# A change to a kernel

A Trainium2 kernel in raw Bass. Each change is traced through the code before it is run; then its result is given, and at the end why.

## The reference

~~~python
import numpy as np
import jax
import jax.numpy as jnp
def _softmax(x, axis=-1):
    return jax.nn.softmax(x, axis=axis)
def _gelu(x):
    return jax.nn.gelu(x, approximate=True)
def _silu(x):
    return jax.nn.silu(x)
def _sigmoid(x):
    return jax.nn.sigmoid(x)
def _layernorm(x, axis=-1, eps=1e-05):
    m = jnp.mean(x, axis=axis, keepdims=True)
    v = jnp.var(x, axis=axis, keepdims=True)
    return (x - m) / jnp.sqrt(v + eps)
def _scatter_add(tgt, idx, src, axis=0):
    return tgt.at[idx].add(src)
def _segment_sum(src, seg, n):
    return jax.ops.segment_sum(src, seg, n)
kernel_name = 'mk_gnn_preln_d1_gnn_r8_884bc8'
def setup_inputs(seed: int=0):
    np.random.seed(seed)
    _w = jnp.asarray
    def _rec_inputs():
        import jax
        import jax.numpy as jnp
        _gk = jax.random.key(seed)
        x = -0.000202 + 1 * jax.random.normal(jax.random.fold_in(_gk, 1), (12500, 128), jnp.float32)
        src = jax.random.randint(jax.random.fold_in(_gk, 2), (400000,), 0, 12500, jnp.int32)
        dst = jnp.minimum((12500 * jax.random.uniform(jax.random.fold_in(_gk, 3), (400000,)) ** 2.0).astype(jnp.int32), 99999)
        _o = jnp.argsort(dst, stable=True)
        src = src[_o]
        dst = dst[_o]
        edge_attr_32 = 0.000196303 + 1.00016 * jax.random.normal(jax.random.fold_in(_gk, 13), (400000, 32), jnp.float32)
        edge_weight1 = jax.random.uniform(jax.random.fold_in(_gk, 14), (400000, 1), jnp.float32, 0.0, 1)
        node_vec1 = jax.random.uniform(jax.random.fold_in(_gk, 15), (12500, 1), jnp.float32, 0.0, 1)
        return (x, src, dst, edge_attr_32, edge_weight1, node_vec1)
    x, src, dst, edge_attr_32, edge_weight1, node_vec1 = _rec_inputs()
    def _L0_gnn_setup():
        import jax, jax.numpy as jnp
        import numpy as np
        N, E = (6250, 100000)
        C, A_ALL, RAD_IN, FC1, FC2 = (128, 256, 32, 64, 64)
        H, AH, VH = (8, 16, 16)
        def _radial_mlp(x, w1, b1, w2, b2, w3, b3):
            x = jax.nn.silu(x @ w1 + b1)
            x = jax.nn.silu(x @ w2 + b2)
            return x @ w3 + b3
        def _smooth_leaky_relu(x, a=0.2):
            return 0.5 * (1.0 + a) * x + 0.5 * (1.0 - a) * x * (2.0 * jax.nn.sigmoid(x) - 1.0)
        def _segment_softmax(scores, seg, num_segments):
            m = jax.ops.segment_max(scores, seg, num_segments=num_segments)
            m = jnp.where(jnp.isfinite(m), m, 0.0)
            e = jnp.exp(scores - m[seg])
            s = jax.ops.segment_sum(e, seg, num_segments=num_segments)
            return e / (s[seg] + 1e-16)
        key = jax.random.key(seed)
        ks = jax.random.split(key, 16)
        def g(k, shape):
            scale = 1.0 / np.sqrt(shape[0])
            return jax.random.normal(k, shape, dtype=jnp.float32) * scale
        return {'node_input': jax.random.normal(ks[0], (N, C), dtype=jnp.float32), 'node_attr': jnp.ones((N, 1), jnp.float32), 'edge_attr': jax.random.uniform(ks[1], (E, 1), dtype=jnp.float32), 'edge_scalars': jax.random.normal(ks[2], (E, RAD_IN), dtype=jnp.float32), 'edge_src': jax.random.randint(ks[3], (E,), 0, N, dtype=jnp.int32), 'edge_dst': jax.random.randint(ks[4], (E,), 0, N, dtype=jnp.int32), 'batch': jnp.zeros((N,), jnp.int32), 'w_src': g(ks[5], (C, C)), 'b_src': jnp.zeros((C,), jnp.float32), 'w_dst': g(ks[6], (C, C)), 'fc_w1': g(ks[7], (RAD_IN, FC1)), 'fc_b1': jnp.zeros((FC1,), jnp.float32), 'fc_w2': g(ks[8], (FC1, FC2)), 'fc_b2': jnp.zeros((FC2,), jnp.float32), 'fc_w3': g(ks[9], (FC2, C)), 'fc_b3': jnp.zeros((C,), jnp.float32), 'w_sep': g(ks[10], (C, A_ALL)), 'b_sep': jnp.zeros((A_ALL,), jnp.float32), 'alpha_dot': jax.random.normal(ks[11], (1, H, AH), dtype=jnp.float32) * np.sqrt(2.0 / (H * AH)), 'w_proj': g(ks[12], (H * VH, C)), 'b_proj': jnp.zeros((C,), jnp.float32)}
    _L0_gnn_all = _L0_gnn_setup()
    _L0_gnn_in = {k: v for k, v in _L0_gnn_all.items() if k in ('w_src', 'b_src', 'w_dst', 'fc_w1', 'fc_b1', 'fc_w2', 'fc_b2', 'fc_w3', 'fc_b3', 'w_sep', 'b_sep', 'alpha_dot', 'w_proj', 'b_proj')}
    del _L0_gnn_all
    return {'x': x, 'src': src, 'dst': dst, 'edge_attr_32': edge_attr_32, 'edge_weight1': edge_weight1, 'node_vec1': node_vec1, 'L0_gnn_w_src': _L0_gnn_in['w_src'], 'L0_gnn_b_src': _L0_gnn_in['b_src'], 'L0_gnn_w_dst': _L0_gnn_in['w_dst'], 'L0_gnn_fc_w1': _L0_gnn_in['fc_w1'], 'L0_gnn_fc_b1': _L0_gnn_in['fc_b1'], 'L0_gnn_fc_w2': _L0_gnn_in['fc_w2'], 'L0_gnn_fc_b2': _L0_gnn_in['fc_b2'], 'L0_gnn_fc_w3': _L0_gnn_in['fc_w3'], 'L0_gnn_fc_b3': _L0_gnn_in['fc_b3'], 'L0_gnn_w_sep': _L0_gnn_in['w_sep'], 'L0_gnn_b_sep': _L0_gnn_in['b_sep'], 'L0_gnn_alpha_dot': _L0_gnn_in['alpha_dot'], 'L0_gnn_w_proj': _L0_gnn_in['w_proj'], 'L0_gnn_b_proj': _L0_gnn_in['b_proj']}
def reference(x, src, dst, edge_attr_32, edge_weight1, node_vec1, L0_gnn_w_src, L0_gnn_b_src, L0_gnn_w_dst, L0_gnn_fc_w1, L0_gnn_fc_b1, L0_gnn_fc_w2, L0_gnn_fc_b2, L0_gnn_fc_w3, L0_gnn_fc_b3, L0_gnn_w_sep, L0_gnn_b_sep, L0_gnn_alpha_dot, L0_gnn_w_proj, L0_gnn_b_proj):
    import jax
    import jax.numpy as jnp
    def _L0_gnn_ref(node_input, node_attr, edge_attr, edge_scalars, edge_src, edge_dst, batch, w_src, b_src, w_dst, fc_w1, fc_b1, fc_w2, fc_b2, fc_w3, fc_b3, w_sep, b_sep, alpha_dot, w_proj, b_proj):
        import jax, jax.numpy as jnp
        import numpy as np
        N, E = (6250, 100000)
        C, A_ALL, RAD_IN, FC1, FC2 = (128, 256, 32, 64, 64)
        H, AH, VH = (8, 16, 16)
        def _radial_mlp(x, w1, b1, w2, b2, w3, b3):
            x = jax.nn.silu(x @ w1 + b1)
            x = jax.nn.silu(x @ w2 + b2)
            return x @ w3 + b3
        def _smooth_leaky_relu(x, a=0.2):
            return 0.5 * (1.0 + a) * x + 0.5 * (1.0 - a) * x * (2.0 * jax.nn.sigmoid(x) - 1.0)
        def _segment_softmax(scores, seg, num_segments):
            m = jax.ops.segment_max(scores, seg, num_segments=num_segments)
            m = jnp.where(jnp.isfinite(m), m, 0.0)
            e = jnp.exp(scores - m[seg])
            s = jax.ops.segment_sum(e, seg, num_segments=num_segments)
            return e / (s[seg] + 1e-16)
        n_nodes = node_input.shape[0]
        n_edges = edge_src.shape[0]
        msg_src = node_input @ w_src + b_src
        msg_dst = node_input @ w_dst
        message = msg_src[edge_src] + msg_dst[edge_dst]
        rad_w = _radial_mlp(edge_scalars, fc_w1, fc_b1, fc_w2, fc_b2, fc_w3, fc_b3)
        message = message * edge_attr * rad_w
        message = message @ w_sep + b_sep
        msg_h = message.reshape(n_edges, H, AH + VH)
        alpha = _smooth_leaky_relu(msg_h[:, :, :AH])
        value = msg_h[:, :, AH:]
        score = jnp.einsum('ehk,ahk->eh', alpha, alpha_dot)
        att = _segment_softmax(score, edge_dst, n_nodes)[..., None]
        out = jax.ops.segment_sum(value * att, edge_dst, num_segments=n_nodes)
        out = out.reshape(n_nodes, H * VH)
        return out @ w_proj + b_proj
    batch0 = jnp.zeros((12500,), jnp.int32)
    h = jnp.maximum(_layernorm(x, axis=-1), 0.0)
    x = x + _L0_gnn_ref(h, node_vec1, edge_weight1, edge_attr_32, src, dst, batch0, L0_gnn_w_src, L0_gnn_b_src, L0_gnn_w_dst, L0_gnn_fc_w1, L0_gnn_fc_b1, L0_gnn_fc_w2, L0_gnn_fc_b2, L0_gnn_fc_w3, L0_gnn_fc_b3, L0_gnn_w_sep, L0_gnn_b_sep, L0_gnn_alpha_dot, L0_gnn_w_proj, L0_gnn_b_proj)
    return x
_drawn_inputs = setup_inputs
def setup_inputs(seed=0):
    import zlib
    import numpy as np
    out = dict(_drawn_inputs(seed))
    spreads = {'L0_gnn_b_src': (0.0, 0.8),
     'L0_gnn_fc_b1': (0.0, 0.8),
     'L0_gnn_fc_b2': (0.0, 0.304),
     'L0_gnn_fc_b3': (0.0, 0.1),
     'L0_gnn_b_sep': (0.0, 0.1),
     'L0_gnn_b_proj': (0.0, 0.1)}
    factors = {'L0_gnn_alpha_dot': 8.0}
    for name, (base, spread) in spreads.items():
        noise = np.random.default_rng([zlib.crc32(name.encode()), seed]).standard_normal(out[name].shape)
        drawn = base * np.exp(spread * noise) if base else spread * noise
        out[name] = jnp.asarray(drawn.astype(out[name].dtype))
    for name, factor in factors.items():
        out[name] = (out[name] * factor).astype(out[name].dtype)
    return out
~~~

## The kernel

This version passes the check below. Parts that the changes do not touch are left out, as marked.

~~~python
import concourse.bass as bass
from concourse import mybir
from contextlib import ExitStack
P = 128
N, E, C = 12500, 400000, 128
RAD, FC = 32, 64
# ... lines 7 to 12 stand in the diff
G = 16
LAG = 30
NI = -(-(NT + NB - 1) // (2 * G)) * 2 * G
NTILE = NI // 2
NG = NTILE // G
TPAD = NI - NB + 1
EPAD = TPAD * CE
NK = NI // P
STEP = 2 ** (G - 1)
# ... lines 22 to 24 left out
AW = H * HV
# ... lines 26 to 31 left out
NQ = -(-EPAD // TE)
def need(eng, sem, count):
    if isinstance(count, int) and count <= 0:
        return
    eng.wait_ge(sem, count)
# ... lines 37 to 49 left out
def gnn_kernel(nc, x, src, dst, edge_attr, edge_weight, w_src, b_src, w_dst, fc_w1, fc_b1, fc_w2, fc_b2,
# ... lines 51 to 55 left out
    def sb(name, shape, dt=f32):
        return ctx.enter_context(nc.sbuf_tensor(name, shape, dt))
    def dram(name, shape, dt=f32):
        return nc.dram_tensor(name, shape, dt, kind="Internal").ap()
    def column(v):
        return v.rearrange("(p a) -> p a", a=1)
    def spread(v, n):
        return bass.AP(tensor=v.tensor, offset=v.offset, ap=[[0, n], [1, v.shape[0]]])
    def flat(v):
        return v.rearrange("t e -> (t e)")
    msg_src = dram("msg_src", (NB * P, C))
    msg_dst = dram("msg_dst", (NB, P, PARTS * C))
    src_s = dram("src_s", (TPAD, CE), i32)
    dst_s = dram("dst_s", (TPAD, CE))
    ea_s = dram("ea_s", (TPAD, CE))
    records_by_low = dram("records_by_low", (E, RW))
    attrs_by_low = dram("attrs_by_low", (E, RAD))
# ... lines 73 to 80 stand in the diff
    row_pens = dram("row_pens", (NG, 2 * G))
    sums = dram("sums", (NI, P, AW))
    with ctx:
        ident = sb("ident", [P, P])
        iota_row = sb("iota_row", [P, P])
        first_node = sb("first_node", [P, 1])
        row_number = sb("row_number", [P, 1])
        keep = sb("keep", [P, NI])
        rel_tab = sb("rel_tab", [P, 2 * NI])
        steer = sb("steer", [1, NI // G], i32)
# ... lines 91 to 101 left out
        b3 = sb("b3", [P, 1])
# ... lines 103 to 114 left out
        rad_ps = ctx.enter_context(nc.psum_tensor("rad_ps", [P, 2, 512], f32))
# ... lines 116 to 129 left out
        with ExitStack() as part, nc.Block() as block:
            def tb(name, shape, dt=f32):
                return part.enter_context(nc.sbuf_tensor(name, shape, dt))
            def ts(name):
                return part.enter_context(nc.semaphore(name))
# ... lines 135 to 204 left out
        with ExitStack() as part, nc.Block() as block:
            def tb(name, shape, dt=f32):
                return part.enter_context(nc.sbuf_tensor(name, shape, dt))
            def ts(name):
                return part.enter_context(nc.semaphore(name))
# ... lines 210 to 242 left out
            def _(sp):
                flag = sp.value_load(unsorted[0:1, 0:1], min_val=0, max_val=1)
                with sp.If(flag == 1):
                    sp.wait_ge(s_est, 96)
                    for n, moving, n_digit, n_ops, free, loaded, vec, prod, (scat, go) in loops:
                        with sp.Fori(0, NS) as t:
# ... lines 249 to 253 left out
                            else:
                                sp.dma_start(keys[:, :, :], subtiles(records_by_low)[bass.ds(t, 1)].rearrange("o p s f -> p (o s) f")).then_inc(loaded, 16)
                            if moving:
                                rows = subtiles(edge_attr if n == 0 else attrs_by_low)
                                sp.dma_start(moved[:, :, :], rows[bass.ds(t, 1)].rearrange("o p s f -> p (o s) f")).then_inc(loaded, 16)
                    sp.wait_ge(s_c2, 2)
                    sp.dma_start(attrs[E:NQ * TE, :].rearrange("(p j) f -> p (j f)", p=P), no_rows[:, :]).then_inc(s_ain, 16)
                    sp.wait_ge(s_ain, 16)
                    sp.wait_ge(s_sorted, 1)
                    with sp.Fori(0, NQ) as t:
# ... lines 264 to 267 left out
                        sp.dma_start(attr_t_sorted[bass.ds(2 * t, 2)].rearrange("c f e -> (c f) e"), rows_t[:, :]).then_inc(s_ast, 16)
# ... lines 269 to 273 left out
            def _(pool):
                flag = pool.value_load(unsorted[0:1, 0:1], min_val=0, max_val=1)
                with pool.If(flag == 1):
# ... lines 277 to 280 left out
                    for n, moving, n_digit, n_ops, free, loaded, vec, prod, (scat, go) in loops:
                        if not moving:
                            continue
                        with pool.Fori(0, NS) as t:
                            for s in range(SS):
                                pool.wait_ge(vec, (t * SS + s + 1) * n_ops)
                                pool.sem_inc(go, 1)
                                at = bass.IndirectOffsetOnAxis(ap=where[:, s:s + 1], axis=0)
                                if n == 0:
                                    pool.indirect_dma_start(records_by_low[0:E], at, keys[:, s], None).then_inc(scat[0], 16)
                                    pool.indirect_dma_start(attrs_by_low[0:E], at, moved[:, s], None).then_inc(scat[1], 16)
                                else:
# ... lines 293 to 295 left out
                                    pool.indirect_dma_start(attrs[0:E], at, moved[:, s], None).then_inc(scat[3], 16)
# ... lines 297 to 303 left out
            def _(dve):
                flag = dve.value_load(unsorted[0:1, 0:1], min_val=0, max_val=1)
                with dve.If(flag == 1):
# ... lines 307 to 312 left out
                    for n, moving, n_digit, n_ops, free, loaded, vec, prod, (scat, go) in loops:
# ... lines 314 to 316 left out
                        else:
                            dve.tensor_tensor_scan(place[:, :], ones[:, :], total[:, :], 0.0, ALU.mult, ALU.add).then_inc(s_base, 1)
# ... lines 319 to 367 left out
        with ExitStack() as part, nc.Block() as block:
            def tb(name, shape, dt=f32):
                return part.enter_context(nc.sbuf_tensor(name, shape, dt))
            def ts(name):
                return part.enter_context(nc.semaphore(name))
# ... lines 373 to 405 left out
            ea_g = tb("ea_g", [P, 2, CE])
# ... lines 407 to 413 left out
            rel_b = tb("rel_b", [P, 2, CE], bf16)
# ... lines 415 to 431 left out
            s_out = [ts(f"rows_stored{u}") for u in range(2)]
# ... lines 433 to 437 left out
            wpieces = [(a, min(a + 512, NI)) for a in range(0, NI, 512)]
# ... lines 439 to 443 left out
            def _(sp):
# ... lines 445 to 452 left out
                loads.append((b3[:, :], column(fc_b3)))
# ... lines 454 to 461 left out
                def store_nodes(b):
                    sp.wait_ge(s_src, b + 1)
                    sp.dma_start(msg_src[P * b:P * (b + 1), :], src_out[:, b % S]).then_inc(s_nst[b % S], 16)
                    sp.wait_ge(s_p1, b + 1)
                    sp.dma_start(msg_dst[b], dst_parts[:, b % S].rearrange("p n c -> p (n c)").bitcast(f32)).then_inc(s_nst[b % S], 16)
                def store_rows(k):
# ... lines 468 to 478 stand in the diff
                for b in range(NB):
                    store_nodes(b)
                    k = prepass_at(b, 9)
                    if k is not None:
                        store_rows(k)
# ... lines 484 to 486 left out
                    if b == NB - 2:
                        sp.wait_ge(s_line, 16)
                        sp.wait_ge(s_word, 3)
                        sp.dma_start(lines[:, :, 0:NI], per_item.unsqueeze(0)).then_inc(s_line, 16)
                sp.dma_start(pen_rows[NI:NI + 1, :], pen[0:1, 0]).then_inc(s_out[0], 16)
# ... lines 492 to 494 left out
                sp.wait_ge(s_out[0], 80 * ((NK + 1) // 2) + 16)
                sp.wait_ge(s_out[1], 80 * (NK // 2))
# ... lines 497 to 499 left out
            def _(pool):
                pool.iota(iota_w[:, :], [[1, NI]], base=0, channel_multiplier=0,
# ... lines 502 to 504 left out
                def gather_rows(k):
# ... lines 506 to 512 left out
                    at = bass.IndirectOffsetOnAxis(ap=chunk_c[:, k:k + 1], axis=0)
                    pool.indirect_dma_start(drow[:, u, 1:CE + 1], None, dst_s, at).then_inc(s_dg[u], 16)
                    pool.indirect_dma_start(drow[:, u, 0:1], None, flat(dst_s).rearrange("(e a) -> e a", a=1),
                                            bass.IndirectOffsetOnAxis(ap=prev_c[:, k:k + 1], axis=0)).then_inc(s_dg[u], 16)
                    pool.indirect_dma_start(src_g[:, u], None, src_s, at).then_inc(s_sg[u], 16)
                    pool.indirect_dma_start(ea_g[:, u], None, ea_s, at).then_inc(s_eg[u], 16)
# ... lines 519 to 521 left out
            def _(dve):
# ... lines 523 to 540 left out
                dve.scalar_tensor_tensor(begun_by[:, :], first_node[:, :], 1.0 / P, begun_by[:, :], ALU.mult, ALU.add).then_inc(s_v, 1)
# ... lines 542 to 544 left out
                dve.tensor_scalar(begun[:, 1:NI + 1], iota_w[:, :], begun_by[:, :], None, ALU.is_ge).then_inc(s_v, 1)
# ... lines 546 to 552 left out
                dve.scalar_tensor_tensor(chunk_f[:, :], columns[:, 0], -1.0, item_number[:, :], ALU.mult, ALU.add).then_inc(s_ci, 1)
# ... lines 554 to 559 left out
                dve.tensor_scalar(prev_f[:, :], chunk_f[:, :], float(CE), -1.0, ALU.mult, ALU.add).then_inc(s_ci, 1)
# ... lines 561 to 570 left out
                dve.tensor_tensor(keep[:, 1:NI], blocks[:, 1:NI], blocks[:, 0:NI - 1], ALU.is_equal).then_inc(s_word, 1)
# ... lines 572 to 588 left out
                dve.tensor_scalar(rstd[:, :], rstd[:, :], 1.0 / C, 1e-5, ALU.mult, ALU.add).then_inc(s_bn, 1)
# ... lines 590 to 594 left out
                dve.scalar_tensor_tensor(shift[:, :], mean[:, :], -0.5, rstd[:, :], ALU.mult, ALU.mult).then_inc(s_rstd, 1)
                def steering(n):
                    if n == 0:
                        dve.wait_ge(s_word, 3)
                        dve.tensor_scalar(moves[:, :, 1:G], keep[0:1, :].rearrange("o (w i) -> o w i", i=G)[:, :, 1:G], -1.0, 1.0, ALU.mult, ALU.add).then_inc(s_word, 1)
                    elif n == 1:
                        dve.wait_ge(s_word, 4)
                        dve.tensor_tensor(moves[:, :, :], moves[:, :, :], weights[:, :, :], ALU.mult).then_inc(s_word, 1)
# ... lines 603 to 622 left out
                def item_steps(k):
# ... lines 624 to 632 left out
                    dve.tensor_tensor(chg[:, u], d, drow[:, u, 0:CE], ALU.not_equal).then_inc(s_row, 1)
# ... lines 634 to 643 left out
                    dve.tensor_reduce(item_rows[:, 1, k:k + 1], chg[:, u, 1:CE], mybir.AxisListType.X, ALU.add).then_inc(s_row, 1)
# ... lines 645 to 648 left out
                    dve.tensor_scalar(item_rows[:, 1, k:k + 1], item_rows[:, 1, k:k + 1], -BIG, None, ALU.mult).then_inc(s_row, 1)
                    dve.wait_ge(s_row, b + 8)
                    dve.tensor_scalar(mask[:, u], inside[:, u], -BIG, None, ALU.mult).then_inc(s_row, 1)
                def indices(k):
# ... lines 653 to 655 left out
                    dve.tensor_copy(idx_t[:, u].rearrange("p (i r) -> p i r", r=2),
                                    turned_ps[u][:, 0:CE].rearrange("p (r i) -> p i r", r=2)).then_inc(s_idxd, 1)
                    dve.tensor_copy(rel_tab[:, CE * k:CE * (k + 1)].rearrange("p (i r) -> p i r", r=2),
                                    turned_ps[u][:, CE:2 * CE].rearrange("p (r i) -> p i r", r=2)).then_inc(s_idxd, 1)
# ... lines 660 to 778 left out
        with ExitStack() as part, nc.Block() as block:
            def tb(name, shape, dt=f32):
                return part.enter_context(nc.sbuf_tensor(name, shape, dt))
            def ts(name):
                return part.enter_context(nc.semaphore(name))
            U, R, V = 4, 4, 32
            KS = 21
            AHEAD = U - 1
# ... lines 787 to 797 stand in the diff
            h1 = tb("h1", [P, 2, 2, P])
            h2 = tb("h2", [P, 2, 2, P])
            rads = tb("rads", [P, 4, TE])
            msgT = tb("msgT", [P, 2, TE])
            sil = tb("sil", [P, 8, TE])
            vals = tb("vals", [P, V, SUB, C])
            hot = tb("hot", [P, 4, SUB, P])
            wval = tb("wval", [P, 4, SUB, H, HV])
            run = tb("run", [P, R, 2, AW])
            rescaled = tb("rescaled", [P, AW])
            mask = tb("mask_g", [P, TE], bf16)
            pen = tb("pen_g", [P, TE + 2], bf16)
            row_pen = tb("row_pen", [H, 2 * G])
            rel_first = tb("rel_first", [H, 1])
            shifted = tb("shifted", [P, TE])
            fwd = tb("fwd", [P, TE])
            bwd = tb("bwd", [P, TE])
# ... lines 815 to 817 left out
            drop = tb("drop", [H, 1])
            drop_w = tb("drop_w", [H, H])
            drop_hot = tb("drop_hot", [H, P])
            carried = tb("carried", [P, 2, G])
            carry_in = tb("carry_in", [P, 2])
            wT = tb("wT", [P, SUB, P])
# ... lines 824 to 833 stand in the diff
            s_a, s_sil, s_al, s_v, s_vout = ts("alpha_in_done"), ts("silu_done"), ts("alpha_done"), ts("values_done"), ts("values_copied")
            s_sc, s_hot, s_pc, s_wv, s_agg, s_run = ts("scores_done"), ts("hot_done"), ts("weights_copied"), ts("weighted"), ts("aggregated"), ts("run_done")
            s_soft = ts("softmax_steps")
            s_x1, s_x2, s_exp, s_wp, s_wT = ts("ends_by_head"), ts("carries_by_row"), ts("exp_done"), ts("weights_turned"), ts("weights_by_edge")
            s_fp = ts("factor_product")
            def there(t):
                return not isinstance(t, int) or 0 <= t < NTILE
# ... lines 841 to 844 left out
            def edges(v):
                return v.rearrange("(t i) e -> t (i e)", i=2)
            pen_by_row = bass.AP(tensor=pen_rows.tensor, offset=pen_rows.offset,
                                 ap=[[G * TE, NG], [TE, 4], [4 * TE, 4], [1, TE + 1]])
            mask_by_row = mask_rows.rearrange("(n q a i) e -> n a q (i e)", q=4, a=4, i=2)
            @block.sync
            def _(sp):
                at = {}
                held = {}
                to_come = {}
                def steer_to(g, j):
                    half = j % (G // 2)
                    if half == 0:
                        at["word"] = sp.value_load(steer[0:1, bass.ds(2 * g + j // (G // 2), 1)], min_val=0, max_val=NB * STEP - 1)
                        at["block"] = at["word"] // STEP
                        for m in range(1, 2 * half):
                            at["block"] = at["block"] + (at["word"] // 2 ** (m - 1)) % 2
                    out = []
                    for i in range(2):
                        m = 2 * half + i
                        if m:
                            at["block"] = at["block"] + (at["word"] // 2 ** (m - 1)) % 2
                        at["block"] = nc.s_assert_within(sp.snap(at["block"]), 0, NB - 1, skip_runtime_bounds_check_because="there are NB blocks")
                        chunk = nc.s_assert_within(2 * (G * g + j) + i - at["block"], 0, TPAD - 1,
                                                   skip_runtime_bounds_check_because="the numbers of an item's chunk and block add up to its own")
                        out.append((chunk, at["block"]))
                    return out
                def load_attr(g, j, attr_v):
# ... lines 873 to 877 left out
                    for i, (c, b) in enumerate(items):
                        sp.dma_start(attr[2 * RAD * i:2 * RAD * (i + 1), u], attr_v[bass.ds(c, 1)].rearrange("o f e -> (o f) e")).then_inc(s_attr[u // 2], 16)
                    to_come[t] = [b for c, b in items]
                def load(g, j):
                    t = G * g + j
                    u = j % U
                    need(sp, s_D, t - U + 1)
                    for i, b in enumerate(to_come.pop(t)):
                        rows = msg_dst[bass.ds(b, 1)].rearrange("o p c -> p (o c)")
                        slot = win[:, u, i].rearrange("p n c -> p (n c)").bitcast(f32)
                        if t < U:
                            sp.dma_start(slot, rows).then_inc(s_win[u], 16)
# ... lines 890 to 900 stand in the diff
                        rows = slice(32 * a, 32 * (a + 1))
                        sp.dma_start(mask[rows, :],
                                     mask_by_row[bass.ds(n, 1), a].rearrange("o q e -> (o q) e").unsqueeze(1).broadcast_to((4, H, TE))).then_inc(s_pm, 16)
                        sp.dma_start(pen[rows, 0:TE + 1],
                                     pen_by_row[bass.ds(n, 1), a].rearrange("o q e -> (o q) e").unsqueeze(1).broadcast_to((4, H, TE + 1))).then_inc(s_pm, 16)
                    sp.dma_start(row_pen[:, :], row_pens[bass.ds(n, 1), :].broadcast_to((H, 2 * G))).then_inc(s_pm, 16)
# ... lines 907 to 916 stand in the diff
                        if there(t + AHEAD_A):
                            load_attr(*later(g, j, AHEAD_A), attr_v)
                        if there(t + AHEAD):
                            load(*later(g, j, AHEAD))
                        if there(t) and j == 1:
                            if not (isinstance(g, int) and g == 0):
                                sp.wait_ge(s_gath[U - 1], 64 * U * g)
                                sp.dma_start(idx[:, 1], idx_rows[bass.ds(2 * g + 1, 1)].rearrange("o p c -> p (o c)")).then_inc(s_idx[1], 16)
                        if there(t) and j == 9 and group(g + 1):
                            sp.wait_ge(s_gath[U - 1], 64 * U * g + 128)
# ... lines 927 to 933 stand in the diff
                    for j in range(AHEAD_A):
                        load_attr(0, j, attr_v)
                        if j < AHEAD:
                            load(0, j)
                    stream(sp, step)
                flag = sp.value_load(unsorted[0:1, 0:1], min_val=0, max_val=1)
                with sp.If(flag == 0):
# ... lines 941 to 948 stand in the diff
                    t = G * g + j
                    u = j % U
                    if j % 8 == 0:
                        pool.wait_ge(s_idx[j // 8], 16 * g + 16)
                    need(pool, s_xT, t - U + 1)
                    pool.sem_inc(s_go, 1)
                    for s in range(SUB):
                        at = SUB * (j % 8) + s
                        pool.indirect_dma_start(gath[:, u, s], None, msg_src,
                                                bass.IndirectOffsetOnAxis(ap=idx[:, j // 8, at:at + 1], axis=0)).then_inc(s_gath[u], 16)
                stream(pool, gather, NG)
            @block.vector
            def _(dve):
                def soft(n, j):
# ... lines 963 to 968 left out
                    elif j == 2:
                        dve.wait_ge(s_soft, k + 1)
                        dve.tensor_tensor_scan(fwd[:, :], pen[:, 0:TE], shifted[:, :], -BIG, ALU.add, ALU.max).then_inc(s_soft, 1)
                    elif j == 3:
                        dve.tensor_tensor_scan(bwd[:, :][:, ::-1], pen[:, 1:TE + 1][:, ::-1], shifted[:, :][:, ::-1], -BIG, ALU.add, ALU.max).then_inc(s_soft, 1)
                        dve.wait_ge(s_soft, k + 2)
                        dve.tensor_scalar(ends[:, 0:G], sel[:, :], fwd[:, TE - 1:TE], None, ALU.mult).then_inc(s_soft, 1)
                    elif j == 4:
                        dve.wait_ge(s_soft, k + 4)
                        dve.tensor_scalar(ends[:, G:2 * G], sel[:, :], bwd[:, 0:1], None, ALU.mult).then_inc(s_soft, 1)
                        dve.wait_ge(s_soft, k + 5)
                        dve.tensor_tensor(fwd[:, :], fwd[:, :], bwd[:, :], ALU.max).then_inc(s_soft, 1)
                    elif j == 6:
                        dve.wait_ge(s_x1, n + 1)
                        dve.tensor_copy(ends_h[:, :], rad_ps[0:H, 1, X1:X1 + 2 * G]).then_inc(s_soft, 1)
# ... lines 984 to 989 left out
                    elif j == 8:
# ... lines 991 to 993 left out
                        dve.tensor_tensor(carried[:, :, :], rad_ps[:, 1, X2:X2 + 2 * G].rearrange("p (w n) -> p w n", n=G),
                                          sel[:, :].unsqueeze(1).broadcast_to((P, 2, G)), ALU.mult).then_inc(s_soft, 1)
# ... lines 996 to 998 left out
                    elif j == 9:
                        dve.wait_ge(s_soft, k + 14)
                        dve.tensor_tensor_scan(bwd[:, :], pen[:, 0:TE], fwd[:, :], carry_in[:, 0:1], ALU.add, ALU.max).then_inc(s_soft, 1)
                    elif j == 10:
                        dve.wait_ge(s_soft, k + 15)
                        dve.tensor_tensor_scan(fwd[:, :][:, ::-1], pen[:, 1:TE + 1][:, ::-1], bwd[:, :][:, ::-1], carry_in[:, 1:2],
# ... lines 1005 to 1007 left out
                    elif j == 12:
                        dve.wait_ge(s_exp, n + 1)
                        dve.tensor_scalar(drop[:, :], drop[:, :], -1.0, None, ALU.add).then_inc(s_soft, 1)
                        dve.tensor_scalar(drop_hot[:, :], iota_row[0:H, :], rel_first[:, :], None, ALU.is_equal).then_inc(s_soft, 1)
                        dve.wait_ge(s_soft, k + 18)
                        dve.tensor_scalar(drop_w[:, :], ident[0:H, 0:H], drop[:, :], None, ALU.mult).then_inc(s_soft, 1)
                    elif j == 14:
                        dve.wait_ge(s_fp, n + 1)
# ... lines 1016 to 1033 stand in the diff
                    need(dve, s_agg, a - 2)
                    dve.tensor_tensor(hot[:, u:u + 2].rearrange("p n s q -> p (n s) q"), iota_row[:, :].unsqueeze(1).broadcast_to((P, 2 * SUB, P)),
                                      rel_tab[:, bass.ds(SUB * a, 2 * SUB)].unsqueeze(2).broadcast_to((P, 2 * SUB, P)), ALU.is_equal).then_inc(s_hot, 1)
                def weigh(g, j):
                    a = G * g + j
                    u = j % 4
# ... lines 1040 to 1044 left out
                    for n in range(2):
                        at = 32 * ((j + n) % 4) + H * (j // 4)
                        last = dve.tensor_tensor(wval[:, u + n, :, :, 0:AH],
                                                 vals[:, slot + n].rearrange("p s (h k) -> p s h k", h=H),
                                                 wT[:, :, at:at + H].unsqueeze(3).broadcast_to((P, SUB, H, AH)), ALU.mult)
                    last.then_inc(s_wv, 1)
                def accumulate(g, j):
                    a = G * g + j
                    r = j % R
                    dve.wait_ge(s_agg, a + 1)
                    need(dve, s_run, 2 * a)
                    before = run[:, (j - 1) % R, 1]
                    if j == 0:
                        dve.wait_ge(s_soft, KS * g + KS)
                        dve.tensor_tensor(rescaled[:, :].rearrange("p (h k) -> p h k", h=H), before.rearrange("p (h k) -> p h k", h=H),
# ... lines 1060 to 1066 stand in the diff
                    dve.scalar_tensor_tensor(run[:, r, 1], run[:, r, 0], keep[:, bass.ds(2 * a + 1, 1)], rad_ps[:, j % 2, AW:2 * AW],
                                             ALU.mult, ALU.add).then_inc(s_run, 1)
                def step(g, j):
                    t = G * g + j
                    if there(t):
                        dve.wait_ge(s_xT, t + 1)
                        dve.wait_ge(s_rads, t // 2 + 1)
                        need(dve, s_v, t - 1)
                        dve.tensor_tensor(msgT[:, j % 2], xT_ps[:, :], rads[:, j % 4], ALU.mult).then_inc(s_msg, 1)
                    if group(g - 1) and j == 14:
                        soft(g - 1, j)
                    if there(t - LAG):
                        accumulate(*later(g, j, -LAG))
                    if j % 2 == 0:
                        if there(t) and there(t + 2):
                            prepare_hotT(*later(g, j, 2))
                        if there(t + 2 - LAG):
                            mark(*later(g, j, 2 - LAG))
                    elif there(t + 1 - LAG):
                        weigh(*later(g, j, 1 - LAG))
                    if group(g - 1) and j != 14:
                        soft(g - 1, j)
                    if there(t):
                        dve.wait_ge(s_a, t + 1)
                        dve.wait_ge(s_sil, t + 1)
                        dve.scalar_tensor_tensor(sil[:, j % 8], a_ps[:, :], 0.25, sil[:, j % 8], ALU.mult, ALU.add).then_inc(s_al, 1)
                        if j % 2 and there(t + 1):
                            scale_rad(*later(g, j, 1))
                dve.memset(run[:, R - 1, 1], 0.0)
# ... lines 1096 to 1101 left out
            def _(act):
                def first(k):
                    act.wait_ge(s_z1, k + 1)
                    need(act, s_z2, k)
                    act.activation(h1[:, :, :, :].rearrange("p i n e -> p i (n e)"), z_ps[:, :, 0:CE], ACT.Silu, bias=b1[:, :]).then_inc(s_h1, 1)
                def second(k):
                    act.wait_ge(s_z2, k + 1)
                    act.wait_ge(s_z1, min(k + 2, NPAIR))
# ... lines 1110 to 1112 left out
                def copy_values(g, j):
# ... lines 1114 to 1117 left out
                    act.activation(vals[:, bass.ds(G * (g % 2) + j, 1)].rearrange("p o s c -> p (o s c)"), v_ps[:, :], ACT.Copy).then_inc(s_vout, 1)
                def copy_weights(g, j):
                    a = G * g + j
                    need(act, s_agg, a - 2)
                    for n in range(2):
                        at = 32 * ((j + n) % 4) + H * (j // 4)
# ... lines 1124 to 1158 left out
            def _(pe):
                def z1(k):
# ... lines 1161 to 1164 left out
                    for i in range(2):
                        rows = slice(FC * i, FC * (i + 1))
                        for r in range(2):
                            last = pe.matmul(z_ps[FC * r:FC * (r + 1), i, 0:CE], lhsT=w1[rows, r, rows],
                                             rhs=attr[rows, 2 * u:2 * u + 2].rearrange("p n e -> p (n e)"), start=True, stop=True,
                                             tile_position=(FC * i, FC * r))
                    last.then_inc(s_z1, 1)
                def z2(k):
                    pe.wait_ge(s_h1, k + 1)
                    need(pe, s_h2, k)
                    for r in range(2):
                        rows = slice(FC * r, FC * (r + 1))
                        for n in range(2):
                            last = pe.matmul(z_ps[FC * n:FC * (n + 1), r, CE:2 * CE], lhsT=w2[rows, rows], rhs=h1[rows, :, n, :], start=True, stop=True,
                                             tile_position=(FC * r, FC * n))
                    last.then_inc(s_z2, 1)
                def radial(k):
                    pe.wait_ge(s_h2, k + 1)
                    need(pe, s_rads, k)
                    for n in range(2):
                        rows = slice(FC * n, FC * (n + 1))
                        for q in range(2):
                            cols = slice(FC * q, FC * (q + 1))
                            last = pe.matmul(rad_ps[cols, n, :], lhsT=w3[rows, cols], rhs=h2[rows].rearrange("p i r e -> p (i r e)"), start=True, stop=True,
                                             tile_position=(FC * n, FC * q))
# ... lines 1190 to 1196 stand in the diff
                        cols = slice(CE * i, CE * (i + 1))
                        for n in range(PARTS):
                            last = pe.matmul(xT_ps[:, cols], lhsT=win[:, j % U, i, n], rhs=hotT[:, j % 4, cols],
                                             start=(i == 0 and n == 0), stop=False, skip_group_check=True)
                    last.then_inc(s_D, 1)
                def aggregate(g, j):
# ... lines 1203 to 1206 left out
                    need(pe, s_run, 2 * a - 2)
                    for i in range(2):
                        for r in range(2):
                            s = 2 * i + r
                            last = pe.matmul(rad_ps[:, j % 2, AW * i:AW * (i + 1)], lhsT=hot[:, j % 4, s], rhs=wval[:, j % 4, s].rearrange("p h k -> p (h k)"),
# ... lines 1212 to 1221 left out
                def soft(n, j):
                    if j == 6:
                        pe.wait_ge(s_soft, KS * n + 5)
                        pe.matmul(rad_ps[0:H, 1, X1:X1 + 2 * G], lhsT=head_of[:, :], rhs=ends[:, :], start=True, stop=True).then_inc(s_x1, 1)
                    elif j == 8:
                        pe.wait_ge(s_soft, KS * n + 9)
                        pe.matmul(rad_ps[:, 1, X2:X2 + G], lhsT=head_of_t[:, :], rhs=carry[:, 0:G], start=True, stop=True)
                        pe.matmul(rad_ps[:, 1, X2 + G:X2 + 2 * G], lhsT=head_of_t[:, :], rhs=carry[:, 19:19 + G], start=True, stop=True).then_inc(s_x2, 1)
# ... lines 1230 to 1235 left out
                    elif j == 14:
                        pe.wait_ge(s_soft, KS * n + 20)
                        pe.matmul(rad_ps[:, 1, XF:XF + H], lhsT=drop_hot[:, :], rhs=drop_w[:, :], start=True, stop=True).then_inc(s_fp, 1)
# ... lines 1239 to 1241 left out
                def step(g, j):
                    t = G * g + j
                    q = j % 2
                    if there(t):
                        pe.wait_ge(s_gath[j % U], 64 * (4 * g + j // U) + 64)
# ... lines 1247 to 1250 left out
                        pe.wait_ge(s_rads, t // 2 + 1)
# ... lines 1252 to 1291 left out
        with ExitStack() as part, nc.Block() as block:
            def tb(name, shape, dt=f32):
                return part.enter_context(nc.sbuf_tensor(name, shape, dt))
            def ts(name):
                return part.enter_context(nc.semaphore(name))
# ... lines 1297 to 1307 left out
            s_bias, s_bw, s_out = ts("biases_added"), ts("bias_projected"), ts("out_stored")
# ... lines 1309 to 1314 left out
            def load_sums(eng, q, i):
# ... lines 1316 to 1318 left out
                eng.dma_start(agg[:, u, i].rearrange("p h k -> p (h k)"), sums[bass.ds(last, 1)].rearrange("o p c -> p (o c)")).then_inc(s_in[u], 16)
            @block.sync
            def _(sp):
                def store(c):
                    sp.wait_ge(s_fin, CH // 2 * (c + 1))
                    if c < NB // CH - 1:
                        sp.dma_start(out[P * CH * c:P * CH * (c + 1), :].rearrange("(b p) c -> p b c", p=P), rows_x[:, CH * c:CH * (c + 1)]).then_inc(s_out, 16)
                    else:
                        sp.dma_start(out[P * CH * c:P * (NB - 1), :].rearrange("(b p) c -> p b c", p=P), rows_x[:, CH * c:NB - 1]).then_inc(s_out, 16)
                        sp.dma_start(out[P * (NB - 1):N, :], rows_x[0:tail, NB - 1]).then_inc(s_out, 16)
# ... lines 1329 to 1335 left out
                sp.wait_ge(s_out, 16 * (NB // CH + 1))
            @block.gpsimd
            def _(pool):
                pool.wait_ge(s_bw, 5)
                for q in range(NP):
                    pair = rows_x[:, 2 * q:2 * q + 2]
                    pool.wait_ge(s_mean, 2 * q + 2)
                    pool.tensor_tensor(shared[:, q % 2], bias_out[:, :].unsqueeze(1).broadcast_to((P, 2, C)),
                                       share[:, q % S].unsqueeze(2).broadcast_to((P, 2, C)), ALU.mult).then_inc(s_bias, 1)
                    pool.wait_ge(s_bias, 2 * q + 1)
                    pool.wait_ge(s_xb, q // (CH // 2) + 1)
                    pool.tensor_tensor(pair, pair, shared[:, q % 2], ALU.add).then_inc(s_bias, 1)
            @block.vector
            def _(dve):
# ... lines 1350 to 1363 left out
                def divide(q):
# ... lines 1365 to 1367 left out
                    dve.tensor_tensor(mean[:, u].rearrange("p i (h k) -> p (i h) k", h=H), agg[:, u, :, :, 0:AH].rearrange("p i h k -> p (i h) k"),
                                      den[:, u].rearrange("p i h -> p (i h)").unsqueeze(2).broadcast_to((P, 2 * H, AH)), ALU.mult).then_inc(s_mean, 1)
                    need(dve, s_bias, 2 * (q - S) + 1)
                    dve.tensor_tensor(share[:, u], agg[:, u, :, 0, AH], den[:, u, :, 0], ALU.mult).then_inc(s_mean, 1)
                def finish(q):
                    pair = rows_x[:, 2 * q:2 * q + 2].rearrange("p b c -> p (b c)")
                    dve.wait_ge(s_mm, q + 1)
                    dve.wait_ge(s_bias, 2 * q + 2)
                    dve.tensor_tensor(pair, PS[2 + q % 2][:, 0:2 * C], pair, ALU.add).then_inc(s_fin, 1)
# ... lines 1377 to 1379 left out
                for q in range(NP):
# ... lines 1381 to 1385 left out
                    if q % (CH // 2) == 0:
# ... lines 1387 to 1389 left out
                        dve.tensor_tensor(chunk, chunk, bproj[:, :].unsqueeze(1).broadcast_to((P, CH, C)), ALU.add).then_inc(s_xb, 1)
# ... lines 1391 to 1458 left out
~~~

## The check

Each version is built for the chip and then run in the instruction-level simulator with its race detector on. The run must end, and the outputs must be finite and agree with the reference within bounds. A version can fail by a data race, a semaphore race, a deadlock, NaN or inf, wrong values, a read of memory that it has not written, or a refusal by the build. The simulator fills memory that was never written with NaN and refuses most reads of bytes that still belong to an earlier tile.

## Change 1, to the kernel above

~~~diff
--- before.py
+++ after.py
@@ -7,6 +7,8 @@
 H, AH = 8, 16
 NB = -(-N // P)
 CE = 2 * P
+REL_W = CE // 2
+ROW_W = REL_W + CE
 TE = 2 * CE
 SUB = TE // P
 NT = -(-E // CE)
@@ -73,8 +75,7 @@
     attrs = dram("attrs", (NQ * TE, RAD))
     attr_t_sorted = dram("attr_t_sorted", (NQ * 2, 2 * RAD, P))
     idx_rows = dram("idx_rows", (2 * NG, P, 2 * G), i32)
-    rel_rows = dram("rel_rows", (NI, CE), bf16)
-    ea_rows = dram("ea_rows", (NI, CE))
+    edge_rows = dram("edge_rows", (NI, ROW_W))
     mask_rows = dram("mask_rows", (NI, CE), bf16)
     pen_rows = dram("pen_rows", (NI + 1, CE), bf16)
     per_item = dram("per_item", (3, NI))
@@ -468,11 +469,11 @@
                     u = k % 2
                     rows = slice(P * k, P * (k + 1))
                     sp.wait_ge(s_eg[u], 16 * (k // 2 + 1))
-                    sp.dma_start(ea_rows[rows, :], ea_g[:, u]).then_inc(s_out[u], 16)
+                    sp.dma_start(edge_rows[rows, REL_W:ROW_W], ea_g[:, u]).then_inc(s_out[u], 16)
                     sp.wait_ge(s_row, RS * (k + 1))
                     sp.dma_start(pen_rows[rows, :], pen[:, u]).then_inc(s_out[u], 16)
                     sp.dma_start(mask_rows[rows, :], mask[:, u]).then_inc(s_out[u], 16)
-                    sp.dma_start(rel_rows[rows, :], rel_b[:, u]).then_inc(s_out[u], 16)
+                    sp.dma_start(edge_rows[rows, 0:REL_W], rel_b[:, u].bitcast(f32)).then_inc(s_out[u], 16)
                     sp.wait_ge(s_idxd, 2 * k + 1)
                     sp.dma_start(idx_rows[8 * k:8 * (k + 1)].rearrange("g p c -> p g c"),
                                  idx_t[:, u].rearrange("p (g c) -> p g c", g=8)).then_inc(s_out[u], 16)
@@ -787,11 +788,11 @@
             UA = 8
             AHEAD_A = UA - 1
             NPAIR = NTILE // 2
+            LAST = NT - 1 + NB - 1
             X1, X2, XF = 2 * AW, 2 * AW + 32, 2 * AW + 64
             attr = tb("attr", [P, UA, P])
             win = tb("win", [P, U, 2, PARTS, C], f32r)
-            rel_bc = tb("rel_bc", [P, U, TE], bf16)
-            ea_bc = tb("ea_bc", [P, U, TE])
+            rows_bc = tb("rows_bc", [P, 2, 4, ROW_W])
             idx = tb("idx", [P, 2, 2 * G], i32)
             gath = tb("gath", [P, U, SUB, C])
             hotT = tb("hotT", [P, 4, TE], f32r)
@@ -824,10 +825,10 @@
             factor = tb("factor", [P, H])
             s_attr = [ts(f"attr_in{u}") for u in range(UA // 2)]
             s_win = [ts(f"window_in{u}") for u in range(U)]
-            s_ea = [ts(f"edge_weight_in{u}") for u in range(U)]
+            s_rows = [ts(f"edge_rows_in{u}") for u in range(2)]
             s_gath = [ts(f"gathered{u}") for u in range(U)]
             s_idx = [ts(f"indices_in{n}") for n in range(2)]
-            s_rst = [ts(f"run_stored{r}") for r in range(R)]
+            s_rst = [ts(f"run_stored{r}") for r in range(2)]
             s_pm, s_go, s_clear = ts("masks_in"), ts("gathers_begun"), ts("cleared")
             s_z1, s_h1, s_z2, s_h2, s_rad, s_rads = ts("z1_done"), ts("h1_done"), ts("z2_done"), ts("h2_done"), ts("rad_done"), ts("rad_scaled")
             s_hotT, s_D, s_xT, s_msg = ts("hotT_done"), ts("dst_rows_done"), ts("xT_done"), ts("message_done")
@@ -890,11 +891,12 @@
                         else:
                             sp.dma_start(slot, rows, cond=(b != held[u, i])).then_inc(s_win[u], 16)
                         held[u, i] = b
-                    if t >= U:
-                        need(sp, s_rads, (t - U) // 2 + 1)
-                        need(sp, s_hotT, (t - U) // 2 + 1)
-                    sp.dma_start(rel_bc[:, u], edges(rel_rows)[bass.ds(t, 1), :].broadcast_to((P, TE))).then_inc(s_win[u], 16)
-                    sp.dma_start(ea_bc[:, u], edges(ea_rows)[bass.ds(t, 1), :].broadcast_to((P, TE))).then_inc(s_ea[u], 16)
+                    if t % 2 == 0:
+                        k = t // 2
+                        need(sp, s_rads, k - 1)
+                        need(sp, s_hotT, k - 1)
+                        sp.dma_start(rows_bc[:, k % 2].rearrange("p i w -> p (i w)"),
+                                     edge_rows.rearrange("(k i) w -> k (i w)", i=4)[bass.ds(k, 1), :].broadcast_to((P, 4 * ROW_W))).then_inc(s_rows[k % 2], 16)
                 def load_masks(n):
                     need(sp, s_soft, KS * n - 1)
                     for a in range(4):
@@ -907,10 +909,18 @@
                     sp.dma_start(rel_first[:, :], per_item[2:3, :].rearrange("o (n i) -> (o n) i", i=2 * G)[bass.ds(n, 1), 0:1].broadcast_to((H, 1)),
                                  allow_slow_non_contiguous=True).then_inc(s_pm, 16)
                 def store(g, j):
-                    a = G * g + j
-                    r = j % R
-                    sp.wait_ge(s_run, 2 * a + 2)
-                    sp.dma_start(sums[bass.ds(2 * a, 2)].rearrange("i p c -> p i c"), run[:, r]).then_inc(s_rst[r], 16)
+                    k = (G * g + j) // 2
+                    h = k % 4
+                    if h == 0:
+                        at["stored"] = sp.value_load(steer[0:1, bass.ds(k // 4, 1)], min_val=0, max_val=NB * STEP - 1)
+                    sp.wait_ge(s_run, 4 * k + 4)
+                    rows = sums[bass.ds(4 * k, 4)].rearrange("i p c -> p i c")
+                    pair = run[:, 2 * (k % 2):2 * (k % 2) + 2].rearrange("p n i c -> p (n i) c")
+                    if h == 3 or k >= LAST // 4:
+                        sp.dma_start(rows, pair).then_inc(s_rst[k % 2], 16)
+                    else:
+                        ends_here = (at["stored"] // 2 ** (4 * h)) % 16
+                        sp.dma_start(rows, pair, cond=(ends_here != 0)).then_inc(s_rst[k % 2], 16)
                 def stepper(attr_v):
                     def step(g, j):
                         t = G * g + j
@@ -927,7 +937,7 @@
                             sp.dma_start(idx[:, 0], idx_rows[bass.ds(2 * g + 2, 1)].rearrange("o p c -> p (o c)")).then_inc(s_idx[0], 16)
                         if group(g) and j == 14:
                             load_masks(g)
-                        if there(t - LAG - 1):
+                        if j % 2 == 0 and there(t - LAG - 1):
                             store(*later(g, j, -LAG - 1))
                     for half in range(2):
                         sp.dma_start(idx[:, half], idx_rows[half]).then_inc(s_idx[half], 16)
@@ -941,8 +951,8 @@
                     stepper(attr_t)
                 with sp.Else():
                     stepper(attr_t_sorted)
-                for r in range(R):
-                    sp.wait_ge(s_rst[r], 16 * (NTILE // R))
+                for r in range(2):
+                    sp.wait_ge(s_rst[r], 16 * (NPAIR // 2))
             @block.gpsimd
             def _(pool):
                 def gather(g, j):
@@ -1016,18 +1026,18 @@
                         dve.tensor_scalar(factor[:, :], rad_ps[:, 1, XF:XF + H], 1.0, None, ALU.add).then_inc(s_soft, 1)
                 def prepare_hotT(g, j):
                     t = G * g + j
-                    for n in range(2):
-                        dve.wait_ge(s_win[(j + n) % U], 48 * (4 * g + j // U) + 48)
+                    dve.wait_ge(s_rows[(t // 2) % 2], 16 * (t // 4) + 16)
                     need(dve, s_D, t - 2)
-                    dve.tensor_scalar(hotT[:, j % 4:j % 4 + 2].rearrange("p n e -> p (n e)"), rel_bc[:, j % U:j % U + 2].rearrange("p n e -> p (n e)"),
+                    dve.tensor_scalar(hotT[:, j % 4:j % 4 + 2].rearrange("p n (i e) -> p (n i) e", i=2), rows_bc[:, (t // 2) % 2, :, 0:REL_W].bitcast(bf16),
                                       row_number[:, :], None, ALU.is_equal).then_inc(s_hotT, 1)
                 def scale_rad(g, j):
                     t = G * g + j
                     dve.wait_ge(s_rad, t // 2 + 1)
-                    for n in range(2):
-                        dve.wait_ge(s_ea[(j + n) % U], 16 * (4 * g + j // U) + 16)
-                    dve.scalar_tensor_tensor(rads[:, j % 4:j % 4 + 2], rad_ps[:, :, :], b3[:, :],
-                                             ea_bc[:, j % U:j % U + 2], ALU.add, ALU.mult).then_inc(s_rads, 1)
+                    k = t // 2
+                    dve.wait_ge(s_rows[k % 2], 16 * (k // 2) + 16)
+                    dve.scalar_tensor_tensor(rads[:, j % 4:j % 4 + 2].rearrange("p n (i e) -> p (n i) e", i=2),
+                                             rad_ps[:, :, :].rearrange("p n (i e) -> p (n i) e", i=2), b3[:, :],
+                                             rows_bc[:, k % 2, :, REL_W:ROW_W], ALU.add, ALU.mult).then_inc(s_rads, 1)
                 def mark(g, j):
                     a = G * g + j
                     u = j % 4
@@ -1060,7 +1070,7 @@
                                           factor[:, :].unsqueeze(2).broadcast_to((P, H, HV)), ALU.mult).then_inc(s_clear, 1)
                         dve.wait_ge(s_clear, g + 2)
                         before = rescaled[:, :]
-                    need(dve, s_rst[r], 16 * (4 * g + j // R))
+                    need(dve, s_rst[r // 2], 16 * (4 * g + j // R))
                     dve.scalar_tensor_tensor(run[:, r, 0], before, keep[:, bass.ds(2 * a, 1)], rad_ps[:, j % 2, 0:AW],
                                              ALU.mult, ALU.add).then_inc(s_run, 1)
                     dve.wait_ge(s_run, 2 * a + 1)
@@ -1190,7 +1200,7 @@
                     last.then_inc(s_rad, 1)
                 def dst_part(g, j):
                     t = G * g + j
-                    pe.wait_ge(s_win[j % U], 48 * (4 * g + j // U) + 48)
+                    pe.wait_ge(s_win[j % U], 32 * (4 * g + j // U) + 32)
                     pe.wait_ge(s_hotT, t // 2 + 1)
                     need(pe, s_msg, t)
                     for i in range(2):
~~~

### Trace

**Step 1. Hunks in order.**
- Constants: `REL_W = 128`, `ROW_W = 384`.
- DRAM: `rel_rows` and `ea_rows` become one `edge_rows (NI, 384)` in fp32.
- Prepass `store_rows`: two stores are retargeted to column ranges of `edge_rows`; `rel_b` is bitcast.
- Tiles: `rel_bc` and `ea_bc` become `rows_bc [P, 2, 4, 384]`; `LAST` is new.
- Semaphores: `s_ea[4]` becomes `s_rows[2]`; `s_rst` goes from 4 to 2.
- `load`: one broadcast DMA per tile pair instead of two per tile.
- `store`: one per pair, conditional on bits of `steer`; called on even `j`; the end waits change.
- DVE: `prepare_hotT` and `scale_rad` read `rows_bc` and wait on `s_rows`; `accumulate` waits on `s_rst[r // 2]`.
- PE: the `s_win` count goes from 48 to 32.

**Step 2. Sizes.** NT = 1563, NB = 98, NT+NB-1 = 1660, NI = 1664, NTILE = 832, NPAIR = 416, NG = 52, NK = 13, LAST = 1659. SBUF per partition: removed 4·512·2 + 4·512·4 = 12288 bytes, added 2·4·384·4 = 12288. The growth is zero.

**Step 3. Are all bytes of `edge_rows` written?** `edge_rows[rows, REL_W:ROW_W]` takes 256 fp32 from `ea_g[:, u]`. `edge_rows[rows, 0:REL_W]` takes `rel_b[:, u].bitcast(f32)`, 256 bf16 as 128 fp32. The column ranges are disjoint, and 13·128 = 1664 rows are covered. Each `k` still makes five stores on `s_out[u]`, so `80 * ((NK + 1) // 2) + 16` holds before the block ends. Both sides of the bitcast store are fp32, so no cast occurs on this HWDGE queue; the Trainium skill ties casting DMAs to GpSimd. The bytes survive.

**Step 4. Does the broadcast row match the tile?** `"(k i) w -> k (i w)", i=4` gives 416 rows of 1536. Pair k holds items 4k..4k+3, which are tiles 2k and 2k+1. The destination `rows_bc[:, k % 2]` flattens to [128, 1536]. In `prepare_hotT`, `[P,4,128]` fp32 becomes `[P,4,256]` bf16, and the output `"p n (i e) -> p (n i) e"` of [P,2,512] is [P,4,256], strides 512 and 256 merging. In `scale_rad` output, PSUM input and `rows_bc[..., REL_W:ROW_W]` are all [P,4,256]. Only one tensor input is from PSUM, which VectorE permits. Shapes and order agree.

**Step 5. Are `k % 2` and `s_rows[k % 2]` legal Python indices?** `stream` is left out. On SP, `to_come.pop(t)` finds a key set four steps earlier by `load_attr`, across group edges, and `if t < U` is a Python branch; both call for integer `t` there. The same helper name drives DVE, and ACT's `min(k + 2, NPAIR)` also suits integers. The printed lines point to integers, though DVE's own unrolling is not shown.

**Step 6. Slot reuse of `rows_bc`.** Pair 0 is loaded at t=0, pair 1 at t=2, pair 2 at t=4 (issued in step 1). For k=2, `need(sp, s_rads, 1)` and `need(sp, s_hotT, 1)` hold until both readers of pair 0 have completed. Middle, k=18 (step 33): counts 17, meaning pairs 0..16 done; slot 0 last held pair 16. Last, k=415: counts 414, pairs 0..413. The old value for t=2k was `(2k-4)//2+1 = k-1`, identical. DVE waits 16·(k//2)+16: k=18 gives 160, the tenth load of that slot. The next load on that semaphore is issued only after both readers' counts, so two loads never fill one count together. Overwrite and partial arrival are both excluded.

**Step 7. `s_win`.** Each tile now adds two window DMAs, 32. `dst_part` waits `32 * (4 * g + j // U) + 32`: t=0 gives 32, t=33 (slot 1, ninth use) gives 288. DVE lost its `s_win` wait; does it read `win`? The changed lines read `rows_bc`, not `win`; `win` is PE's `lhsT`, behind PE's own wait. The refill waits `need(sp, s_D, t - U + 1)`. The conditional window DMA was already counted in full whether or not it moved data, so a skipped copy must still increment.

**Step 8. Store pairing.** At even step t, a = t-31 is odd: t=32 gives a=1, k=0; t=862 gives a=831, k=415. `later` returns the same number, so `(G*g+j)//2` is k. `s_run >= 4k+4` means tiles 2k and 2k+1 have both halves done. `run[:, 2*(k%2):2*(k%2)+2]` is slots (2k)%4 and the next, since `r = j % R`. Source and destination are both [P,4,AW].

**Step 9. Reuse of `run`.** Tile a overwrites the slot of tile a-4, whose pair has parity r//2 and is number (a-4)//4+1 = a//4 in it. The wait is 16·(4g + j//4) = 16·(a//4). a=4: `s_rst[0] >= 16`; a=6: `s_rst[1] >= 16`; a=831: `s_rst[1] >= 16·207`, pair 413. The `before` read of the preceding slot does not disturb a DMA read. The end waits of 16·208 match 208 stores per parity.

**Step 10. Can the later store deadlock?** DVE accumulates tile a in step a+30. Tile 4 (step 34) needs pair 0, stored in SP step 32, which needs DVE through step 31. SP step 32 first runs `load(35)`, needing `s_D >= 32`, tile 31. Tile 6 (step 36) needs SP step 34, with `s_D >= 34` and `s_run >= 8` from DVE step 33. Every dependence points to an earlier step; no cycle appears in the printed lines.

**Step 11. Does the condition skip a row read later?** `steer_to` adds bit m-1 for item m, so item m ends its block when bit m is set. Pair h has items 4h..4h+3, bits 4h..4h+3: h=0 bits 0–3, h=1 bits 4–7, h=2 bits 8–11. h=3 would need bits 12–14 plus the next word, and is stored unconditionally. STEP = 2^15, so block bits begin at 15 and are not read. `k // 4` selects the word of 16 items, 0..103, inside `NI // G = 104`. A fresh word is loaded at every h=0, beginning with k=0, under its own key `at["stored"]`.

**Step 12. The last block.** No later move marks its end. Pairs 414 (items 1656..1659) and 415 (1660..1663) are always stored by `k >= LAST // 4`. A final index of 1659, 1663 or between is therefore written. The calculation of `last` in `load_sums` is left out; the printed read is `sums[bass.ds(last, 1)]`, and its name is a block's last item. Unstored rows are the non-ending ones.

**Step 13. Weighing.** Residual risks are the builder's handling of `bitcast` on a strided slice, the extra live register and unseen lines; none shows a fault. The riskiest new access is the read of conditionally written `sums`, closed by `if h == 3 or k >= LAST // 4` with the bit window `% 16`. Forecast: the version should pass.

Verdict before the run: it passes the check (chance of passing: 84 in 100).

### Result

The version passed the check. It also gave the right result on a Trainium2 chip.

## Why change 1 passed

A near version produced NaN or inf:

~~~text
NonfiniteError: sums has 17408 nan elements, 100%
~~~

From that version to this one:

~~~diff
--- before.py
+++ after.py
@@ -789,4 +789,5 @@
             AHEAD_A = UA - 1
             NPAIR = NTILE // 2
+            LAST = NT - 1 + NB - 1
             X1, X2, XF = 2 * AW, 2 * AW + 32, 2 * AW + 64
             attr = tb("attr", [P, UA, P])
@@ -916,5 +917,5 @@
                     rows = sums[bass.ds(4 * k, 4)].rearrange("i p c -> p i c")
                     pair = run[:, 2 * (k % 2):2 * (k % 2) + 2].rearrange("p n i c -> p (n i) c")
-                    if h == 3:
+                    if h == 3 or k >= LAST // 4:
                         sp.dma_start(rows, pair).then_inc(s_rst[k % 2], 16)
                     else:
~~~

The easiest place to break is the store of the last block. In the near version a pair with `h` below 3 is copied to `sums` only if `ends_here != 0`, and those bits mark that the block number moves on at the following item. Items run to `NT - 1 + NB - 1` = 1659. That item sits at place 11 of the word for items 1648 to 1663, in pair 414 (items 1656 to 1659), where `h` = 2. Nothing moves after it, so its bit 11 is 0 and the pair is skipped unless an earlier block ends among bits 8 to 10. Pair 415 has `h` = 3 and was always stored.

`k >= LAST // 4` gives `k >= 414` and forces that store. The near version lacked it. Its message counts 17408 NaN elements, 100%: 128 · 136, exactly one item's `(P, AW)` row if `AW` is 8 · 17. The printed index `agg[:, u, :, 0, AH]` fits 17 values per head. The two versions differ only in the store of pair 414, so the row that was met unwritten belongs to that pair, and an unstored pair holds no other block's end: it is the row of the last block. The printed load is `sums[bass.ds(last, 1)]`; the line forming `last` is left out. The rule is the check's own: unwritten memory holds NaN.

For other blocks, `steer_to` adds bit `m - 1` to reach item m, so the item at place m ends its block when bit m is set, and `(at["stored"] // 2 ** (4 * h)) % 16` covers a pair's four items.

The trace in hindsight. Steps 11 and 12 decided it: bit m marks an ending item, and the final block has no later move. Step 12 could have added that pair 415 is stored through `h == 3` anyway, so the new condition matters for pair 414 alone. The near run shows that the danger was real. Step 5 rested on the left-out `stream` and inferred integer indices; step 7 inferred that a skipped conditional DMA still increments; step 12 rested on the unseen line for `last`. The pass settles these for this build, and also the strided `bitcast` and the extra register that step 13 left open. The chip result comes from its own run.

To carry over. When a store is made conditional on a marker of the next change, check the final element, which has no next change, and compute which group holds it and whether that group's condition is forced.
